# A change to a kernel

A Trainium2 kernel in Tile for eight cores. Each change is traced through the code before it is run; then its result is given, and at the end why.

## The inputs

From the reference program:

~~~python
kernel_name = 'mk_decoder_preln_d1_seqx_r8_5a46d4'
~~~

The reference program's inputs, by name, type and shape, before any split over the cores:

~~~text
x: bfloat16 [32, 128, 128]
ctx_1024: bfloat16 [32, 128, 128]
L0_attn_W_attn: bfloat16 [384, 128]
L0_attn_b_attn: bfloat16 [384]
L0_attn_W_proj: bfloat16 [128, 128]
L0_attn_b_proj: bfloat16 [128]
L0_xattn_Wk: bfloat16 [128, 128]
L0_xattn_Wv: bfloat16 [128, 128]
L0_xattn_bv: bfloat16 [128]
L0_xattn_Wq: bfloat16 [128, 128]
L0_xattn_bq: bfloat16 [128]
L0_xattn_Wo: bfloat16 [128, 128]
L0_xattn_bo: bfloat16 [128]
L0_ffn_router_w: bfloat16 [8, 128]
L0_ffn_w_gate: bfloat16 [8, 128, 256]
L0_ffn_w_up: bfloat16 [8, 128, 256]
L0_ffn_w_down: bfloat16 [8, 256, 128]
L0_ffn_sw_gate: bfloat16 [128, 256]
L0_ffn_sw_up: bfloat16 [128, 256]
L0_ffn_sw_down: bfloat16 [256, 128]
L0_ffn_gate_w: bfloat16 [1, 128]
~~~

## The kernel

This version passes the check below. Parts that the changes do not touch are left out, as marked.

~~~python
import numpy as np
from contextlib import ExitStack
import concourse.bass as bass
import concourse.tile as tile
from concourse import mybir
from concourse.kernels.custom_comms.mesh import tile_mesh_allgather_device
F32 = mybir.dt.float32
I32 = mybir.dt.int32
BF = mybir.dt.bfloat16
FH = mybir.dt.float16
ALU = mybir.AluOpType
ACT = mybir.ActivationFunctionType
AX = mybir.AxisListType
ENG = mybir.EngineType
B, T, C, NH, HD, E, F = 4, 128, 128, 16, 8, 8, 256
G, GB = 2, 2
GT = GB * T
SC1 = float(1.0 / np.sqrt(HD))
SC2 = float(1.0 / np.sqrt(C))
LATE_ROUTER = 7000.0
BEFORE_SILU = 9000.0
RD_LO, RD_HI = 1e-30, 1e28
def input_shard_spec():
    s = (("core_a", "core_b", "hbm"), None, None)
    return {"x": s, "ctx_1024": s}
def _consts():
# ... lines 27 to 31 left out
    frep = np.tile(f.T, (NH, 1)).astype(np.float32)
# ... lines 33 to 44 left out
    def __init__(self, eng, dur, fn, deps, uses):
        self.engs = eng if isinstance(eng, tuple) else (eng,)
        self.durs = dur if isinstance(dur, tuple) else (dur,)
        self.fns = fn if isinstance(fn, tuple) else (fn,)
        self.uses, self.deps = uses, list(dict.fromkeys(d for d in deps if d is not None))
        self.end = self.start = self.prio = None
        self.eng, self.dur, self.fn = self.engs[0], min(self.durs), self.fns[0]
class Psum:
    def __init__(self, pool, tag, shape, dt, name):
        self.args, self.tag, self.pool, self.t, self.users, self.held = (shape, dt, name), tag, pool, None, [], False
        self.last = None
    def __getitem__(self, key):
        if self.t is None:
            shape, dt, name = self.args
            self.t = self.pool.tile(shape, dt, name=name, tag=self.tag)
        return self.t[key]
class Plan:
    HOP = {"PE": 197.0, "ACT": 155.0, "DVE": 165.0, "POOL": 170.0, "DMA": 0.0}
    SAME = {"PE": 3.0, "ACT": 143.0, "DVE": 127.0, "POOL": 130.0, "DMA": 0.0}
    LOOK = 30.0
    SPARE = 1.5
    WARM_AT = 1500.0
    def __init__(self, slots):
        self.ops, self.slots = [], slots
        self.warm_end = self.warm_fn = None
    def op(self, eng, dur, fn, deps=(), uses=(), bias=0.0, after=0.0):
        o = Op(eng, dur, fn, list(deps), list(uses))
        o.bias, o.after, o.idx = bias, after, len(self.ops)
        for u in o.uses:
            u.users.append(o)
        self.ops.append(o)
        return o
# ... lines 77 to 82 left out
        def prio(o):
            if o.prio is None:
                o.prio = o.dur + max([self.HOP[o.eng] * 0.7 + prio(n) for n in succ[o]], default=0.0)
            return o.prio
# ... lines 87 to 156 left out
def kernel(tc: tile.TileContext, ins: dict, outs: list) -> None:
# ... lines 158 to 162 left out
    V, S, PE, GP = nc.vector, nc.scalar, nc.tensor, nc.gpsimd
    with ExitStack() as es:
        P = es.enter_context(tc.tile_pool(name="persist", bufs=1))
        W = es.enter_context(tc.tile_pool(name="work", bufs=2))
        PM = es.enter_context(tc.psum_pool(name="ps_b", bufs=6))
        PA = es.enter_context(tc.psum_pool(name="ps_acc", bufs=1))
        PD = es.enter_context(tc.psum_pool(name="ps_warm", bufs=1))
        def load(eng, shape, dt, src, name):
            t = P.tile(shape, dt, name=name)
            eng.dma_start(out=t[:], in_=src)
            return t
        x_sb = P.tile([128, B, C], BF, name="x_sb")
# ... lines 175 to 179 left out
        ones = P.tile([128, 128], BF, name="ones")
        GP.memset(ones[:], 1.0)
        ih = P.tile([128, 128], FH, name="ih")
        ib = P.tile([128, 128], BF, name="ib")
# ... lines 184 to 190 left out
        wqx = P.tile([128, C + 1], BF, name="wqx")
# ... lines 192 to 199 left out
        rw = P.tile([9, C], BF, name="rw")
        nc.sync.dma_start(out=rw[0:8, :], in_=ins["L0_ffn_router_w"][:])
        nc.sync.dma_start(out=rw[8:9, :], in_=ins["L0_ffn_gate_w"][:])
        wg = P.tile([128, 9, F], BF, name="wg")
        wu = P.tile([128, 9, F], BF, name="wu")
        wd = P.tile([128, 9, 2, C], BF, name="wd")
# ... lines 206 to 208 left out
        nc.sync.dma_start(out=wu[:, 8, :], in_=ins["L0_ffn_sw_up"][:])
        nc.sync.dma_start(out=wd[:, 0:8, :, :], in_=ins["L0_ffn_w_down"][:].rearrange("e (k p) d -> p e k d", p=128))
        nc.sync.dma_start(out=wd[:, 8, :, :], in_=ins["L0_ffn_sw_down"][:].rearrange("(k p) d -> p k d", p=128))
        shf = load(nc.sync, [128, 2 * GB * C], FH, sh_d[:, :], "shf")
        pmat_t = P.tile([128, 2, T // 2], BF, name="pmat_t")
        GP.affine_select(out=pmat_t[:], in_=ones[:].rearrange("k (j p) -> k j p", j=2), pattern=[[-1, 2], [-2, T // 2]],
                         compare_op=ALU.is_equal, fill=0.0, base=0, channel_multiplier=1)
        tri_t = P.tile([128, 2, T // 2], BF, name="tri_t")
# ... lines 217 to 219 left out
        eps = P.tile([128, 1], F32, name="eps")
        V.memset(eps[:], 1e-5)
        vaug = P.tile([128, B, NH, HD + 1], FH, name="vaug")
        V.memset(vaug[:], 1.0)
        v2 = P.tile([128, B, C + 1], BF, name="v2")
# ... lines 225 to 227 left out
        def sb(shape, dt, name):
            return P.tile(shape, dt, name=name)
        def pm_(shape, dt, name):
            return Psum(PM, "b", shape, dt, name)
        PL = Plan({"b": 6, "y": 1, "d": 1})
        lean = [0.0]
        def op1(*a, **k):
            k["bias"] = k.get("bias", 0.0) + lean[0]
            return PL.op(*a, **k)
        op = op1
# ... lines 238 to 244 left out
        def norm(src, srcdep, dst, name, uses=(), eng="DVE", durs=(200, 223), newton=False):
            st, mv, rs = sb([128, 6], F32, "st" + name), sb([128, 2], F32, "mv" + name), sb([128, 1], F32, "rs" + name)
            a = op("DVE", durs[0], lambda: V.bn_stats(out=st[:], in_=src()), [srcdep], uses)
            m = a = op("DVE", 75, lambda: V.bn_aggr(out=mv[:], in_=st[:]), [a])
            if newton:
                ve, t = sb([128, 1], F32, "ve" + name), sb([128, 1], F32, "tn" + name)
                pl = lambda f, a: op("POOL", 148, f, [a], bias=-3000.0)
                a = pl(lambda: GP.tensor_scalar(out=ve[:], in0=mv[:, 1:2], scalar1=1e-5, scalar2=None, op0=ALU.add), a)
                a = pl(lambda: GP.tensor_scalar(out=rs[:].bitcast(I32), in0=ve[:].bitcast(I32), scalar1=-0.5, scalar2=1597463007.0,
                                                op0=ALU.mult, op1=ALU.add), a)
                for _ in range(3):
                    a = pl(lambda: GP.tensor_tensor(out=t[:], in0=rs[:], in1=rs[:], op=ALU.mult), a)
                    a = pl(lambda: GP.tensor_tensor(out=t[:], in0=t[:], in1=ve[:], op=ALU.mult), a)
                    a = pl(lambda: GP.tensor_scalar(out=t[:], in0=t[:], scalar1=-0.5, scalar2=1.5, op0=ALU.mult, op1=ALU.add), a)
                    a = pl(lambda: GP.tensor_tensor(out=rs[:], in0=rs[:], in1=t[:], op=ALU.mult), a)
            else:
                a = op("ACT", 188, lambda: S.activation(out=rs[:], in_=mv[:, 1:2], func=ACT.Ln, bias=eps[:]), [a])
                a = op("ACT", 94, lambda: S.activation(out=rs[:], in_=rs[:], func=ACT.Exp, scale=-0.5), [a])
                exps.append(a)
            E_ = V if eng == "DVE" else GP
            return op(eng, durs[1], lambda: E_.tensor_scalar(out=dst, in0=src(), scalar1=mv[:, 0:1], scalar2=rs[:], op0=ALU.subtract, op1=ALU.mult), [a, m], uses)
        def evac(dst, src, deps, uses, dur=(158, 131), **k):
            return op(("ACT", "DVE"), dur, (lambda: S.copy(out=dst, in_=src()), lambda: V.tensor_copy(out=dst, in_=src())), deps, uses, **k)
        def transp(dst, src, dep, name):
            tp = pm_([128, T], FH, "tp" + name)
            a = op("PE", 70, lambda: PE.transpose(tp[:], src, ih[:]), [dep, did], [tp])
            return evac(dst, lambda: tp[:], [a], [tp])
        exps, lates = [], []
        yb = [Psum(PA, "y", [128, NH, 16], F32, f"y{b}") for b in range(B)]
        wT_ps = pm_([128, 3, C], BF, "wT_ps")
        wT = sb([128, 4, C], BF, "wT")
        a = None
        for i in range(3):
            a = op("PE", 70, lambda i=i: PE.transpose(wT_ps[:, i, :], wat[:, i, :], ib[:]), [dwat, did], [wT_ps])
        owT = evac(wT[:, 0:3, :], lambda: wT_ps[:], [a], [wT_ps], (371, 460))
        qm, kT, xT = [sb([128, 4, T], FH, f"qm{b}") for b in range(B)], [sb([128, T], FH, f"kT{b}") for b in range(B)], [sb([128, T], FH, f"xT{b}") for b in range(B)]
        oq, ok_, ov_ = [None] * B, [None] * B, [None] * B
        def qkv(b):
            xn = sb([128, C], FH, f"xn1_{b}")
            pool = b >= 2
            a = norm(lambda: x_sb[:, b, :], dx[b], xn[:], f"a{b}", eng="POOL" if pool else "DVE", durs=(202, 763 if pool else 223))
            x_ = transp(xT[b][:], xn[:], a, f"a{b}")
            ps = pm_([128, 3, T], F32, f"qkv{b}")
            a = op("PE", 70, lambda: PE.matmul(ps[:, 1], lhsT=wT[:, 1, :], rhs=xT[b][:], start=True, stop=True), [x_, owT], [ps])
            a = op("PE", 70, lambda: PE.matmul(ps[:, 0], lhsT=wT[:, 0, :], rhs=xT[b][:].rearrange("c (p j) -> c j p", j=2), start=True, stop=True), [a], [ps])
            a = op("PE", 70, lambda: PE.matmul(ps[:, 2], lhsT=xT[b][:], rhs=wT[:, 2, :], start=True, stop=True), [a], [ps])
            ok_[b] = op("DVE", 263, lambda: V.scalar_tensor_tensor(out=kT[b][:], in0=ps[:, 1], scalar=batt[:, 1:2], in1=frep, op0=ALU.add, op1=ALU.mult), [a, dcf], [ps])
            oq[b] = op("DVE", 663, lambda: V.scalar_tensor_tensor(out=qm[b][:], in0=ps[:, 0].unsqueeze(1).to_broadcast([128, 4, T]), scalar=batt[:, 0:1], in1=fq,
                                                                  op0=ALU.add, op1=ALU.mult), [a, dcf], [ps])
            ov_[b] = evac(vaug[:, b, :, 0:HD], lambda: ps[:, 2].rearrange("k (h d) -> k h d", h=NH), [a], [ps], (158, 200))
        oav = [None] * B
        def attn(b):
            prev, spss, scores = [], [pm_([128, 4, T], F32, f"s{b}{j}") for j in range(4)], []
            for j0 in range(0, 4, 2):
                def score(j0=j0):
                    for j in (j0, j0 + 1):
                        PE.matmul(spss[j][:], lhsT=kT[b][32 * j:32 * j + 32, :], rhs=qm[b][32 * j:32 * j + 32, :, :], start=True, stop=True)
                scores += [op("PE", 260, score, [oq[b], ok_[b]], spss[j0:j0 + 2])] * 2
            for j in range(4):
                sps = spss[j]
                pt, pm = sb([128, 4, T], BF, f"pt{b}{j}"), sb([128, 4, T], BF, f"pm{b}{j}")
                a = op("ACT", 478, lambda sps=sps, pt=pt: S.activation(out=pt[:], in_=sps[:], func=ACT.Exp, scale=SC1), [scores[j]], [sps])
                exps.append(a)
                a = op(("POOL", "DVE"), (607, 335), (
                    lambda pt=pt, pm=pm: GP.affine_select(
# ... lines 310 to 312 left out
                def av(j=j, pm=pm):
                    for hh in range(4):
                        h = j * 4 + hh
                        PE.matmul(yb[b][:, h, 0:HD + 1], lhsT=pm[:, hh, :], rhs=vaug[:, b, h, :], start=True, stop=True)
                prev.append(op("PE", 110, av, [a, ov_[b]], [yb[b]]))
            oav[b] = prev
        bp4, mb, kpT = sb([1, C], BF, "bp4"), sb([128, 2 * C + 1], BF, "mb"), sb([128, B, T], FH, "kpT")
        ctxT, bk, rwT, bo = sb([128, B + 1, T], BF, "ctxT"), sb([128, B], F32, "bk"), sb([128, 9], BF, "rwT"), sb([128, C], F32, "bo")
        def prep():
            r = {}
# ... lines 323 to 325 left out
            bps = pm_([1, C], F32, "bps")
            a = op("PE", 70, lambda: PE.matmul(bps[:], lhsT=batt[:, 2:3], rhs=wT[:, 3, :], start=True, stop=False), [a], [bps])
            a = op("PE", 70, lambda: PE.matmul(bps[:], lhsT=ones[0:1, 0:1], rhs=bprow[:], start=False, stop=True), [a, drow], [bps])
            r["bp"] = evac(bp4[:], lambda: bps[:], [a], [bps], (158, 198))
            ctp = pm_([128, B + 1, T], BF, "ctp")
            def tps():
                for b in range(B):
                    PE.transpose(ctp[:, b, :], ctx_sb[:, b, :], ib[:])
                PE.transpose(ctp[:, B, :], wox[:], ib[:])
# ... lines 335 to 340 left out
            b2s = pm_([128, C], F32, "b2s")
            a = op("PE", 70, lambda: PE.matmul(b2s[:], lhsT=bvx[:].to_broadcast([128, 128]), rhs=ctxT[:, B, :], start=True, stop=False), [oc], [b2s])
            a = op("PE", 70, lambda: PE.matmul(b2s[:], lhsT=ones[0:1, :], rhs=borow[:], start=False, stop=True), [a, drow], [b2s])
            ob = evac(bo[:], lambda: b2s[:], [a], [b2s], (158, 198))
            kps = pm_([128, B, T], F32, "kps")
# ... lines 346 to 348 left out
            def vm():
                for b in range(B):
                    PE.matmul(v2ps[:, b, :], lhsT=ctxT[:, b, :], rhs=mb[:, C + 1:2 * C + 1], start=True, stop=True)
            a = op("PE", 240, vm, [om], [v2ps])
            r["v"] = op("DVE", 602, lambda: V.tensor_tensor(out=v2[:, :, 0:C], in0=v2ps[:], in1=bo[:].unsqueeze(1).to_broadcast([128, B, C]), op=ALU.add), [a, ob], [v2ps])
            bkps = pm_([128, B + 8], F32, "bkps")
            def bm():
                for b in range(B):
                    PE.matmul(bkps[:, b:b + 1], lhsT=ctxT[:, b, :], rhs=mb[:, C:C + 1], start=True, stop=True)
# ... lines 358 to 362 left out
            return r
        x2 = [sb([128, C], F32, f"x2_{b}") for b in range(B)]
        x2h = [sb([128, C], FH, f"x2h_{b}") for b in range(B)]
        xn3 = [sb([128, C], FH, f"xn3_{b}") for b in range(B)]
        n3T = [sb([128, GB, T], FH, f"n3T_{g}") for g in range(G)]
        D = [sb([128, 9, T], FH, f"D_{b}") for b in range(B)]
        rds = [sb([128, GB, NH + 1], F32, f"rds_{g}") for g in range(G)]
        ch = [{} for _ in range(B)]
        y_, yT_, x1_, xn2_, n2T_, p2_, cw_ = ([sb([128] + sh, dt, f"{n}{b}") for b in range(B)] for n, sh, dt in (
            ("y", [NH, HD], FH), ("yT", [T], FH), ("x1", [C], F32), ("xn2", [C], FH), ("n2T", [T], FH), ("p2", [T], BF), ("cw", [9], FH)))
        mx_, nm_, ez_, dn_, kp_, tl_, gt_ = ([sb([128, w], F32, f"{n}{b}") for b in range(B)] for n, w in (
            ("mx", 8), ("nm", 1), ("ez", 9), ("dn", 2), ("keep", 8), ("tl", 8), ("gt", 1)))
        def chain(b, r):
            g, i, late, c = b // GB, b % GB, b >= GB, ch[b]
            y, yT, x1, xn2, n2T, p2, cw = y_[b], yT_[b], x1_[b], xn2_[b], n2T_[b], p2_[b], cw_[b]
            mx, nm, ez, dn, keep, tl, gt = mx_[b], nm_[b], ez_[b], dn_[b], kp_[b], tl_[b], gt_[b]
            rd = rds[g][:, i, 0:NH]
            a = op("DVE", 165, lambda: V.reciprocal(out=rd, in_=yb[b][:, :, HD]), oav[b], [yb[b]])
            a = op("DVE", 202, lambda: V.tensor_tensor(out=y[:], in0=yb[b][:, :, 0:HD], in1=rd.unsqueeze(2).to_broadcast([128, NH, HD]), op=ALU.mult), [a], [yb[b]])
            x1p = pm_([128, C], F32, f"x1p{b}")
            t = transp(yT[:], y[:].rearrange("q h d -> q (h d)"), a, f"y{b}")
            def res():
                PE.matmul(x1p[:], lhsT=pmat, rhs=x_sb[:, b, :], start=True, stop=False)
                PE.matmul(x1p[:], lhsT=ones[0:1, 0:T], rhs=bp4[:], start=False, stop=False)
            a = op("PE", 125, res, [a, r["bp"]], [x1p])
            a = op("PE", 70, lambda: PE.matmul(x1p[:], lhsT=yT[:], rhs=wT[:, 3, :], start=False, stop=True), [t, a], [x1p])
            n = norm(lambda: x1p[:], a, xn2[:], f"b{b}", [x1p], durs=(198, 319))
            ox1 = evac(x1[:], lambda: x1p[:], [a], [x1p], (158, 198))
            a = transp(n2T[:], xn2[:], n, f"b{b}")
            s2 = pm_([128, T], F32, f"s2_{b}")
            a = op("PE", 70, lambda: PE.matmul(s2[:], lhsT=kpT[:, b, :], rhs=n2T[:], start=True, stop=True), [a, r["k"]], [s2])
            a = op("ACT", 251, lambda: S.activation(out=p2[:], in_=s2[:], func=ACT.Exp, bias=bk[:, b:b + 1], scale=SC2), [a, r["bk"]], [s2])
            exps.append(a)
            o2 = pm_([128, C + 1], F32, f"o2_{b}")
            a = op("PE", 70, lambda: PE.matmul(o2[:], lhsT=p2[:], rhs=v2[:, b, :], start=True, stop=True), [a, r["v"]], [o2])
            rd2 = rds[g][:, i, NH:NH + 1]
            c["rd"] = a = op("DVE", 71, lambda: V.reciprocal(out=rd2, in_=o2[:, C:C + 1]), [a], [o2])
            a = op("DVE", 263, lambda: V.scalar_tensor_tensor(out=x2[b][:], in0=o2[:, 0:C], scalar=rd2, in1=x1[:], op0=ALU.mult, op1=ALU.add), [a, ox1], [o2])
            lean[0] += LATE_ROUTER if late else 0.0
            c["x2h"] = op(("POOL", "ACT"), (230, 170), (lambda: GP.tensor_copy(out=x2h[b][:], in_=x2[b][:]), lambda: S.copy(out=x2h[b][:], in_=x2[b][:])), [a])
            c["xn3"] = a = norm(lambda: x2[b][:], a, xn3[b][:], f"c{b}", durs=(202, 256), newton=b == 3)
            c["n3T"] = a = transp(n3T[g][:, i, :], xn3[b][:], a, f"c{b}")
            lg = pm_([128, 16], F32, f"lg{b}")
            l = op("PE", 20, lambda: PE.matmul(lg[:, 0:9], lhsT=n3T[g][:, i, :], rhs=rwT[:], start=True, stop=True), [a, r["rw"]], [lg])
            m = op("DVE", 73, lambda: V.max(out=mx[:], in_=lg[:, 0:8]), [l], [lg])
            if late:
                a = op("DVE", 70, lambda: V.tensor_scalar(out=nm[:], in0=mx[:, 0:1], scalar1=-0.5, scalar2=None, op0=ALU.mult), [m])
                h = op("ACT", 60, lambda: S.activation(out=gt[:], in_=lg[:, 8:9], func=ACT.Tanh, scale=0.5), [l], [lg])
                a = op("ACT", 151, lambda: S.activation(out=tl[:], in_=lg[:, 0:8], func=ACT.Tanh, scale=0.5, bias=nm[:]), [a], [lg])
                lates.extend([h, a])
                k = op("DVE", 70, lambda: V.tensor_scalar(out=keep[:], in0=tl[:], scalar1=-1.0, scalar2=1.0, op0=ALU.mult, op1=ALU.add), [a])
                k = op("DVE", 75, lambda: V.reciprocal(out=keep[:], in_=keep[:]), [k])
                a = op("DVE", 75, lambda: V.scalar_tensor_tensor(out=ez[:, 0:8], in0=tl[:], scalar=1.0, in1=keep[:], op0=ALU.add, op1=ALU.mult), [k])
                h = op("DVE", 70, lambda: V.tensor_scalar(out=cw[:, 8:9], in0=gt[:], scalar1=0.5, scalar2=0.5, op0=ALU.mult, op1=ALU.add), [h])
            else:
                a = op("DVE", 70, lambda: V.tensor_scalar(out=nm[:], in0=mx[:, 0:1], scalar1=-1.0, scalar2=None, op0=ALU.mult), [m])
                h = op("ACT", 60, lambda: S.activation(out=ez[:, 8:9], in_=lg[:, 8:9], func=ACT.Exp, scale=-1.0), [l], [lg])
                a = op("ACT", 151, lambda: S.activation(out=ez[:, 0:8], in_=lg[:, 0:8], func=ACT.Exp, bias=nm[:]), [a], [lg])
                exps.extend([h, a])
                h = op("DVE", 69, lambda: V.tensor_scalar(out=dn[:, 1:2], in0=ez[:, 8:9], scalar1=1.0, scalar2=None, op0=ALU.add), [h])
                h = op("DVE", 75, lambda: V.reciprocal(out=gt[:], in_=dn[:, 1:2]), [h])
                h = op("DVE", 69, lambda: V.tensor_copy(out=cw[:, 8:9], in_=gt[:]), [h])
            s = op("DVE", 77, lambda: V.tensor_reduce(out=dn[:, 0:1], in_=ez[:, 0:8], axis=AX.X, op=ALU.add), [a])
            k = op("DVE", 138, lambda: V.scalar_tensor_tensor(out=keep[:], in0=lg[:, 0:8], scalar=mx[:, 1:2], in1=ez[:, 0:8], op0=ALU.is_ge, op1=ALU.mult), [a], [lg])
            s = op("DVE", 75, lambda: V.reciprocal(out=dn[:, 0:1], in_=dn[:, 0:1]), [s])
            a = op("DVE", 100, lambda: V.tensor_scalar(out=cw[:, 0:8], in0=keep[:], scalar1=dn[:, 0:1], scalar2=None, op0=ALU.mult), [k, s])
            c["D"] = []
            for lo in range(0, 9, 2):
                hi = min(lo + 2, 9)
                def dv(lo=lo, hi=hi):
                    for e in range(lo, hi):
                        V.tensor_scalar(out=D[b][:, e, :], in0=ih[:], scalar1=cw[:, e:e + 1], scalar2=None, op0=ALU.mult)
                c["D"].append(op(("POOL", "DVE"), (351 if hi - lo == 2 else 220, 163 * (hi - lo)), (lambda lo=lo, hi=hi: GP.affine_select(
                    out=D[b][:, lo:hi, :], in_=cw[:, lo:hi].unsqueeze(2).to_broadcast([128, hi - lo, T]), pattern=[[0, hi - lo], [-1, T]],
                    compare_op=ALU.is_equal, fill=0.0, base=0, channel_multiplier=1), dv), [a, h]))
        def ffn_parts(g, accv, n3, x3, Dv):
            def res():
                for b in range(GB):
                    for j in range(2):
                        PE.matmul(accv[:, j, :], lhsT=shf[:, (2 * b + j) * 128:(2 * b + j + 1) * 128], rhs=x2h[g * GB + b][:],
                                  start=(b == 0 and j == 0), stop=False, skip_group_check=True)
            def gate(e, gp):
                for k in range(2):
                    PE.matmul(gp[:, k, :], lhsT=wg[:, e, k * 128:(k + 1) * 128], rhs=n3T[g][:].rearrange("c b (j p) -> c j b p", j=2), start=True, stop=True)
            def xp(e0, ne, xps):
                for b in range(GB):
                    PE.matmul(xps[:, 0:ne, b, :], lhsT=xn3[g * GB + b][:], rhs=D[g * GB + b][:, e0:e0 + ne, :], start=True, stop=True)
            def upm(e, i, up, xc):
                for k in range(2):
                    PE.matmul(up[:, k, :], lhsT=wu[:, e, k * 128:(k + 1) * 128], rhs=xc[:, i, :].rearrange("c (b j p) -> c j b p", b=GB, j=2), start=True, stop=True)
            def down(e, hT):
                for j in range(2):
                    for k in range(2):
                        PE.matmul(accv[:, j, :], lhsT=hT[:, k, 128 * j:128 * j + 128], rhs=wd[:, e, k, :], start=False, stop=(e == 8 and k == 1), skip_group_check=True)
            return res, gate, xp, upm, down
        acc = [Psum(*((PA, "y"), (PD, "d"))[g], [128, 2, C], F32, f"acc{g}") for g in range(G)]
        sg = [[sb([128, 2, GT], BF, f"sg{g}{e}") for e in range(9)] for g in range(G)]
        hT = [[sb([128, 2, GT], BF, f"hT{g}{e}") for e in range(9)] for g in range(G)]
        xc = [[sb([128, 2, GT], FH, f"xc{g}{p}") for p in range(5)] for g in range(G)]
        osg = [[None] * 9 for _ in range(G)]
        table, down_, first_gate = [], [None] * G, []
        def gates(g, es):
            _, gate, _, _, _ = ffn_parts(g, acc[g], None, None, None)
            deps = [ch[g * GB + b].get("n3T") for b in range(GB)] if op is op1 else []
            for e in es:
                gp = Psum(PM, "b", [128, 2, GT], F32, f"gp{g}{e}")
                a = op("PE", 270, lambda e=e, gp=gp: gate(e, gp), deps + (table if g or e > 1 else []), [gp])
                first_gate.append(a)
                osg[g][e] = op("ACT", 478, lambda e=e, gp=gp: S.activation(out=sg[g][e][:], in_=gp[:], func=ACT.Silu), [a] + table, [gp])
        def experts(g):
            res, _, xp, upm, down = ffn_parts(g, acc[g], None, None, None)
            first = op is op1
            cs = [ch[g * GB + b] for b in range(GB)]
            last = op("PE", 270, res, [c["x2h"] for c in cs] if first else [], [acc[g]])
            for e0 in range(0, 9, 2):
                ne = min(2, 9 - e0)
                xps = pm_([128, 2, GB, T], F32, f"xps{g}{e0}")
                a = op("PE", 270, lambda e0=e0, ne=ne, xps=xps: xp(e0, ne, xps),
                       [c["D"][e0 // 2] for c in cs] + [c["xn3"] for c in cs] if first else [], [xps])
                x_ = evac(xc[g][e0 // 2][:, 0:ne], lambda ne=ne, xps=xps: xps[:, 0:ne].rearrange("p e b t -> p e (b t)"), [a], [xps], (478, 602) if ne == 2 else (291, 335))
                for i in range(ne):
                    e = e0 + i
                    up = pm_([128, 2, GT], F32, f"up{g}{e}")
                    a = op("PE", 270, lambda e=e, i=i, up=up: upm(e, i, up, xc[g][e // 2]), [x_] + (table if g or e else []), [up])
                    a = op("DVE", 602, lambda e=e, up=up: V.tensor_tensor(out=hT[g][e][:], in0=up[:], in1=sg[g][e][:], op=ALU.mult), [a, osg[g][e]], [up])
                    last = op("PE", 270, lambda e=e: down(e, hT[g][e]), [a, last], [acc[g]])
            down_[g] = last
        flm, fle, fli = sb([128, 2], F32, "flm"), sb([128, 8, 2], F32, "fle"), sb([1, 1], I32, "fli")
        def flags():
            n = GB * (NH + 1)
            ok, okb = sb([128, G, n], F32, "ok"), sb([128, G, n], BF, "okb")
            lo = {"bias": -3e4}
            a = op("POOL", 60, lambda: GP.memset(flm[:], 0.0), **lo)
            last = []
            for g in range(G):
                dv = rds[g][:].rearrange("p b n -> p (b n)")
                a = op("DVE", 86, lambda g=g, dv=dv: V.tensor_scalar(out=ok[:, g], in0=dv, scalar1=RD_LO, scalar2=None, op0=ALU.is_ge), [ch[g * GB + b]["rd"] for b in range(GB)], **lo)
                last.append(op("DVE", 104, lambda g=g, dv=dv: V.scalar_tensor_tensor(out=okb[:, g], in0=dv, scalar=RD_HI, in1=ok[:, g], op0=ALU.is_le, op1=ALU.mult), [a], **lo))
            cnt = pm_([128, G * n], F32, "cnt")
            a = op("PE", 60, lambda: PE.matmul(cnt[:], lhsT=ones[:], rhs=okb[:].rearrange("p g n -> p (g n)"), start=True, stop=True), last, [cnt], **lo)
            a = op("DVE", 130, lambda: V.tensor_reduce(out=flm[:, 0:1], in_=cnt[:], axis=AX.X, op=ALU.add), [a], [cnt], **lo)
            return op("POOL", 100, lambda: tile_mesh_allgather_device(tc, fle[:], flm[:], "R p f -> S p R f", replica_groups=[list(range(8))]), [a] + [d for c in ch for d in c["D"] + [c["x2h"]]])
        def flag_read():
            tot = sb([1, 1], F32, "tot")
            V.tensor_reduce(out=tot[:], in_=fle[0:1, :, 0], axis=AX.X, op=ALU.add)
            V.tensor_scalar(out=fli[:], in0=tot[:], scalar1=8.0 * 128 * G * GB * (NH + 1) - 0.5, scalar2=None, op0=ALU.is_lt)
        def exact_group(g):
            for b in range(g * GB, g * GB + GB):
                yx = PM.tile([128, NH, 16], F32, name="yx", tag="b")
                tps = PM.tile([128, T], BF, name="tps", tag="b")
                PE.transpose(tps[:], tri, ib[:])
                neg = W.tile([128, T], F32, name="neg", tag="neg")
                V.tensor_scalar(out=neg[:], in0=tps[:], scalar1=-1.0, scalar2=1e30, op0=ALU.add, op1=ALU.mult)
                for j in range(4):
                    sps = PM.tile([128, 4, T], F32, name="spx", tag="b")
                    for h in range(4):
                        PE.matmul(sps[:, h, :], lhsT=qm[b][32 * j:32 * j + 32, h, :], rhs=kT[b][32 * j:32 * j + 32, :], start=True, stop=True)
                    sm = W.tile([128, 4, T], F32, name="sm", tag="sm", bufs=1)
                    V.tensor_tensor(out=sm[:], in0=sps[:], in1=neg[:].unsqueeze(1).to_broadcast([128, 4, T]), op=ALU.add)
                    mxx = W.tile([128, 4], F32, name="mxx", tag="mxx")
                    V.tensor_reduce(out=mxx[:], in_=sm[:], axis=AX.X, op=ALU.max)
                    V.tensor_tensor(out=sm[:], in0=sm[:], in1=mxx[:].unsqueeze(2).to_broadcast([128, 4, T]), op=ALU.subtract)
                    pt = W.tile([128, 4, T], BF, name="ptx", tag="ptx")
                    S.activation(out=pt[:], in_=sm[:], func=ACT.Exp, scale=SC1)
                    tpx = PM.tile([128, 4, T], BF, name="tpx", tag="b")
                    for hh in range(4):
                        PE.transpose(tpx[:, hh, :], pt[:, hh, :], ib[:])
                    pm = W.tile([128, 4, T], BF, name="pmx", tag="pmx")
                    V.tensor_copy(out=pm[:], in_=tpx[:])
                    for hh in range(4):
                        h = j * 4 + hh
                        PE.matmul(yx[:, h, 0:HD + 1], lhsT=pm[:, hh, :], rhs=vaug[:, b, h, :], start=True, stop=True)
                i = b % GB
                rd = W.tile([128, NH], F32, name="rd", tag="rd")
                V.reciprocal(out=rd[:], in_=yx[:, :, HD])
                V.tensor_tensor(out=y_[b][:], in0=yx[:, :, 0:HD], in1=rd[:].unsqueeze(2).to_broadcast([128, NH, HD]), op=ALU.mult)
                def tr(dst, src):
                    tp = PM.tile([128, T], FH, name="tpe", tag="b")
                    PE.transpose(tp[:], src, ih[:])
                    V.tensor_copy(out=dst, in_=tp[:])
                def nrm(dst, src):
                    st, mv, rs = (W.tile([128, w], F32, name="e" + n, tag="e" + n) for n, w in (("st", 6), ("mv", 2), ("rs", 1)))
                    V.bn_stats(out=st[:], in_=src)
                    V.bn_aggr(out=mv[:], in_=st[:])
                    S.activation(out=rs[:], in_=mv[:, 1:2], func=ACT.Ln, bias=eps[:])
                    S.activation(out=rs[:], in_=rs[:], func=ACT.Exp, scale=-0.5)
                    V.tensor_scalar(out=dst, in0=src, scalar1=mv[:, 0:1], scalar2=rs[:], op0=ALU.subtract, op1=ALU.mult)
                tr(yT_[b][:], y_[b][:].rearrange("q h d -> q (h d)"))
                x1p = PM.tile([128, C], F32, name="x1pe", tag="b")
                PE.matmul(x1p[:], lhsT=pmat, rhs=x_sb[:, b, :], start=True, stop=False)
                PE.matmul(x1p[:], lhsT=ones[0:1, 0:T], rhs=bp4[:], start=False, stop=False)
                PE.matmul(x1p[:], lhsT=yT_[b][:], rhs=wT[:, 3, :], start=False, stop=True)
                nrm(xn2_[b][:], x1p[:])
                S.copy(out=x1_[b][:], in_=x1p[:])
                tr(n2T_[b][:], xn2_[b][:])
                s2 = PM.tile([128, T], F32, name="s2e", tag="b")
                PE.matmul(s2[:], lhsT=n2T_[b][:], rhs=kpT[:, b, :], start=True, stop=False)
                PE.matmul(s2[:], lhsT=mb[:, C:C + 1].to_broadcast([128, T]), rhs=ctxT[:, b, :], start=False, stop=True)
                m2 = W.tile([128, 1], F32, name="m2", tag="m2")
                V.tensor_reduce(out=m2[:], in_=s2[:], axis=AX.X, op=ALU.max)
                V.tensor_scalar(out=m2[:], in0=m2[:], scalar1=-SC2, scalar2=None, op0=ALU.mult)
                pq = W.tile([128, T], BF, name="pq", tag="pq")
                S.activation(out=pq[:], in_=s2[:], func=ACT.Exp, bias=m2[:], scale=SC2)
                pqT = PM.tile([128, T], BF, name="pqT", tag="b")
                PE.transpose(pqT[:], pq[:], ib[:])
                V.tensor_copy(out=p2_[b][:], in_=pqT[:])
                o2 = PM.tile([128, C + 1], F32, name="o2e", tag="b")
                PE.matmul(o2[:], lhsT=p2_[b][:], rhs=v2[:, b, :], start=True, stop=True)
                rd2 = W.tile([128, 1], F32, name="rd2", tag="rd2")
                V.reciprocal(out=rd2[:], in_=o2[:, C:C + 1])
                V.scalar_tensor_tensor(out=x2[b][:], in0=o2[:, 0:C], scalar=rd2[:], in1=x1_[b][:], op0=ALU.mult, op1=ALU.add)
                V.tensor_copy(out=x2h[b][:], in_=x2[b][:])
                nrm(xn3[b][:], x2[b][:])
                tr(n3T[g][:, i, :], xn3[b][:])
                lg = PM.tile([128, 16], F32, name="lge", tag="b")
                mx, nm, ez, dn, keep, cw = mx_[b], nm_[b], ez_[b], dn_[b], kp_[b], cw_[b]
                PE.matmul(lg[:, 0:9], lhsT=n3T[g][:, i, :], rhs=rwT[:], start=True, stop=True)
                V.max(out=mx[:], in_=lg[:, 0:8])
                V.tensor_scalar(out=nm[:], in0=mx[:, 0:1], scalar1=-1.0, scalar2=None, op0=ALU.mult)
                S.activation(out=ez[:, 0:8], in_=lg[:, 0:8], func=ACT.Exp, bias=nm[:])
                S.activation(out=ez[:, 8:9], in_=lg[:, 8:9], func=ACT.Exp, scale=-1.0)
                V.tensor_scalar(out=dn[:, 1:2], in0=ez[:, 8:9], scalar1=1.0, scalar2=None, op0=ALU.add)
                V.tensor_reduce(out=dn[:, 0:1], in_=ez[:, 0:8], axis=AX.X, op=ALU.add)
                V.reciprocal(out=dn[:], in_=dn[:])
                V.scalar_tensor_tensor(out=keep[:], in0=lg[:, 0:8], scalar=mx[:, 1:2], in1=ez[:, 0:8], op0=ALU.is_ge, op1=ALU.mult)
                V.tensor_scalar(out=cw[:, 0:8], in0=keep[:], scalar1=dn[:, 0:1], scalar2=None, op0=ALU.mult)
                V.tensor_copy(out=cw[:, 8:9], in_=dn[:, 1:2])
                for e in range(9):
                    V.tensor_scalar(out=D[b][:, e, :], in0=ih[:], scalar1=cw[:, e:e + 1], scalar2=None, op0=ALU.mult)
            res, gate, xp, upm, down = ffn_parts(g, acc[g], None, None, None)
            res()
            for e in range(9):
                gp = PM.tile([128, 2, GT], F32, name="gpe", tag="b")
                gate(e, gp)
                sge = W.tile([128, 2, GT], BF, name="sge", tag="sge")
                S.activation(out=sge[:], in_=gp[:], func=ACT.Silu)
                xps = PM.tile([128, 2, GB, T], F32, name="xpe", tag="b")
                xp(e, 1, xps)
                xce = W.tile([128, 1, GT], FH, name="xce", tag="xce")
                V.tensor_copy(out=xce[:], in_=xps[:, 0:1].rearrange("p e b t -> p e (b t)"))
                up = PM.tile([128, 2, GT], F32, name="upe", tag="b")
                upm(e, 0, up, xce)
                he = W.tile([128, 2, GT], BF, name="he", tag="he")
                V.tensor_tensor(out=he[:], in0=up[:], in1=sge[:], op=ALU.mult)
                down(e, he)
        mine = [sb([128, 2, C], BF, f"mine{g}") for g in range(G)]
        every = [sb([128, 8, GT], BF, f"every{g}") for g in range(G)]
        def send(g):
            tile_mesh_allgather_device(tc, every[g][:], mine[g][:].rearrange("p j d -> p (j d)"), "R p f -> S p R f", replica_groups=[list(range(8))])
            ov = out[:].rearrange("(r g b) t d -> g r (b t d)", r=8, g=G)[g].rearrange("r (p f) -> p r f", p=128)
            for i, eng in enumerate((nc.sync, nc.sync if g == 0 else nc.scalar)):
                eng.dma_start(out=ov[:, 4 * i:4 * i + 4, :], in_=every[g][:, 4 * i:4 * i + 4, :])
        for b in range(B):
            lean[0] = 600.0 * (B - 1 - b)
            qkv(b)
# ... lines 618 to 623 left out
        lean[0] = 0.0
        table.append(op("ACT", 1283, lambda: S.preload_act_table_set("silu_and_others"), exps))
        for o in lates:
            o.deps.append(table[0])
        early, todo = set(), list(exps)
        while todo:
            o = todo.pop()
            if o not in early:
                early.add(o)
                o.bias += BEFORE_SILU
                todo += o.deps
        lean[0] = 6000.0
        gates(0, range(9))
        experts(0)
        lean[0] = 0.0
        gates(1, range(9))
        experts(1)
        exch = [flags()]
        d = op("DVE", 335, lambda: V.tensor_copy(out=mine[0][:], in_=acc[0][:]), [down_[0]], [acc[0]], bias=1e5)
        exch.append(op("POOL", 100, lambda: send(0), [d, exch[0]]))
        d = [op("DVE", 200, lambda: V.tensor_copy(out=mine[1][:, 0, :], in_=acc[1][:, 0, :]), [down_[1]], [acc[1]]),
             op("ACT", 200, lambda: S.copy(out=mine[1][:, 1, :], in_=acc[1][:, 1, :]), [down_[1]], [acc[1]])]
        exch.append(op("POOL", 100, lambda: send(1), d + [exch[1]]))
        wps_ = PD.tile([128, 128], F32, name="warm", tag="d")
        PL.warm_fn = lambda: PE.matmul(wps_[:], lhsT=ones[:], rhs=ones[:], start=True, stop=True)
        PL.warm_end = first_gate[0]
        seq = PL.order()
        cut = seq.index(exch[0])
        assert all(o.eng != "POOL" or o in exch for o in seq[cut:])
        with tc.manual_schedule(engines={ENG.PE, ENG.Activation, ENG.DVE, ENG.Pool}):
            for o in seq[:cut]:
                if o.fn is not None:
                    o.fn()
        with tc.manual_schedule(engines={ENG.PE, ENG.Activation, ENG.DVE}):
            for o in seq[cut:]:
                if o.fn is not None:
                    o.fn()
        flag_read()
        bad = nc.values_load(fli[:], engines=[ENG.PE, ENG.Activation, ENG.DVE, ENG.Pool, ENG.SP])
        with tc.If(bad > 0, preferred_fallthrough_block=False):
            for g in range(G):
                exact_group(g)
                V.tensor_copy(out=mine[g][:], in_=acc[g][:])
                send(g)
~~~

## The check

Each version is built for the chip and then run in the instruction-level simulator with its race detector on. The run must end, and the outputs must be finite and agree with the reference within bounds. A version can fail by a data race, a semaphore race, a deadlock, NaN or inf, wrong values, a read of memory that it has not written, or a refusal by the build. The simulator fills memory that was never written with NaN and refuses most reads of bytes that still belong to an earlier tile. Tile gives a tile its slot at its first write; tiles of one tag take their slots in the order in which the code first writes them, while other ready work may be reordered; a deadlock over slots is found when the kernel is built.

## Change 1, to the kernel above

~~~diff
--- before.py
+++ after.py
@@ -405,23 +405,14 @@
             lg = pm_([128, 16], F32, f"lg{b}")
             l = op("PE", 20, lambda: PE.matmul(lg[:, 0:9], lhsT=n3T[g][:, i, :], rhs=rwT[:], start=True, stop=True), [a, r["rw"]], [lg])
             m = op("DVE", 73, lambda: V.max(out=mx[:], in_=lg[:, 0:8]), [l], [lg])
-            if late:
-                a = op("DVE", 70, lambda: V.tensor_scalar(out=nm[:], in0=mx[:, 0:1], scalar1=-0.5, scalar2=None, op0=ALU.mult), [m])
-                h = op("ACT", 60, lambda: S.activation(out=gt[:], in_=lg[:, 8:9], func=ACT.Tanh, scale=0.5), [l], [lg])
-                a = op("ACT", 151, lambda: S.activation(out=tl[:], in_=lg[:, 0:8], func=ACT.Tanh, scale=0.5, bias=nm[:]), [a], [lg])
-                lates.extend([h, a])
-                k = op("DVE", 70, lambda: V.tensor_scalar(out=keep[:], in0=tl[:], scalar1=-1.0, scalar2=1.0, op0=ALU.mult, op1=ALU.add), [a])
-                k = op("DVE", 75, lambda: V.reciprocal(out=keep[:], in_=keep[:]), [k])
-                a = op("DVE", 75, lambda: V.scalar_tensor_tensor(out=ez[:, 0:8], in0=tl[:], scalar=1.0, in1=keep[:], op0=ALU.add, op1=ALU.mult), [k])
-                h = op("DVE", 70, lambda: V.tensor_scalar(out=cw[:, 8:9], in0=gt[:], scalar1=0.5, scalar2=0.5, op0=ALU.mult, op1=ALU.add), [h])
-            else:
-                a = op("DVE", 70, lambda: V.tensor_scalar(out=nm[:], in0=mx[:, 0:1], scalar1=-1.0, scalar2=None, op0=ALU.mult), [m])
-                h = op("ACT", 60, lambda: S.activation(out=ez[:, 8:9], in_=lg[:, 8:9], func=ACT.Exp, scale=-1.0), [l], [lg])
-                a = op("ACT", 151, lambda: S.activation(out=ez[:, 0:8], in_=lg[:, 0:8], func=ACT.Exp, bias=nm[:]), [a], [lg])
-                exps.extend([h, a])
-                h = op("DVE", 69, lambda: V.tensor_scalar(out=dn[:, 1:2], in0=ez[:, 8:9], scalar1=1.0, scalar2=None, op0=ALU.add), [h])
-                h = op("DVE", 75, lambda: V.reciprocal(out=gt[:], in_=dn[:, 1:2]), [h])
-                h = op("DVE", 69, lambda: V.tensor_copy(out=cw[:, 8:9], in_=gt[:]), [h])
+            a = op("DVE", 70, lambda: V.tensor_scalar(out=nm[:], in0=mx[:, 0:1], scalar1=-0.5, scalar2=None, op0=ALU.mult), [m])
+            h = op("ACT", 60, lambda: S.activation(out=gt[:], in_=lg[:, 8:9], func=ACT.Tanh, scale=0.5), [l], [lg])
+            a = op("ACT", 151, lambda: S.activation(out=tl[:], in_=lg[:, 0:8], func=ACT.Tanh, scale=0.5, bias=nm[:]), [a], [lg])
+            lates.extend([h, a])
+            k = op("DVE", 70, lambda: V.tensor_scalar(out=keep[:], in0=tl[:], scalar1=-1.0, scalar2=1.0, op0=ALU.mult, op1=ALU.add), [a])
+            k = op("DVE", 75, lambda: V.reciprocal(out=keep[:], in_=keep[:]), [k])
+            a = op("DVE", 75, lambda: V.scalar_tensor_tensor(out=ez[:, 0:8], in0=tl[:], scalar=1.0, in1=keep[:], op0=ALU.add, op1=ALU.mult), [k])
+            h = op("DVE", 70, lambda: V.tensor_scalar(out=cw[:, 8:9], in0=gt[:], scalar1=0.5, scalar2=0.5, op0=ALU.mult, op1=ALU.add), [h])
             s = op("DVE", 77, lambda: V.tensor_reduce(out=dn[:, 0:1], in_=ez[:, 0:8], axis=AX.X, op=ALU.add), [a])
             k = op("DVE", 138, lambda: V.scalar_tensor_tensor(out=keep[:], in0=lg[:, 0:8], scalar=mx[:, 1:2], in1=ez[:, 0:8], op0=ALU.is_ge, op1=ALU.mult), [a], [lg])
             s = op("DVE", 75, lambda: V.reciprocal(out=dn[:, 0:1], in_=dn[:, 0:1]), [s])
@@ -439,7 +430,7 @@
             def res():
                 for b in range(GB):
                     for j in range(2):
-                        PE.matmul(accv[:, j, :], lhsT=shf[:, (2 * b + j) * 128:(2 * b + j + 1) * 128], rhs=x2h[g * GB + b][:],
+                        PE.matmul(accv[j][:, j, :], lhsT=shf[:, (2 * b + j) * 128:(2 * b + j + 1) * 128], rhs=x2h[g * GB + b][:],
                                   start=(b == 0 and j == 0), stop=False, skip_group_check=True)
             def gate(e, gp):
                 for k in range(2):
@@ -450,12 +441,12 @@
             def upm(e, i, up, xc):
                 for k in range(2):
                     PE.matmul(up[:, k, :], lhsT=wu[:, e, k * 128:(k + 1) * 128], rhs=xc[:, i, :].rearrange("c (b j p) -> c j b p", b=GB, j=2), start=True, stop=True)
-            def down(e, hT):
-                for j in range(2):
+            def down(e, hT, js=(0, 1)):
+                for j in js:
                     for k in range(2):
-                        PE.matmul(accv[:, j, :], lhsT=hT[:, k, 128 * j:128 * j + 128], rhs=wd[:, e, k, :], start=False, stop=(e == 8 and k == 1), skip_group_check=True)
+                        PE.matmul(accv[j][:, j, :], lhsT=hT[:, k, 128 * j:128 * j + 128], rhs=wd[:, e, k, :], start=False, stop=(e == 8 and k == 1), skip_group_check=True)
             return res, gate, xp, upm, down
-        acc = [Psum(*((PA, "y"), (PD, "d"))[g], [128, 2, C], F32, f"acc{g}") for g in range(G)]
+        acc = [[Psum(PA, "y", [128, 2, C], F32, "acc0")] * 2, [Psum(PD, "d", [128, 2, C], F32, "acc10"), Psum(PA, "y", [128, 2, C], F32, "acc11")]]
         sg = [[sb([128, 2, GT], BF, f"sg{g}{e}") for e in range(9)] for g in range(G)]
         hT = [[sb([128, 2, GT], BF, f"hT{g}{e}") for e in range(9)] for g in range(G)]
         xc = [[sb([128, 2, GT], FH, f"xc{g}{p}") for p in range(5)] for g in range(G)]
@@ -473,7 +464,7 @@
             res, _, xp, upm, down = ffn_parts(g, acc[g], None, None, None)
             first = op is op1
             cs = [ch[g * GB + b] for b in range(GB)]
-            last = op("PE", 270, res, [c["x2h"] for c in cs] if first else [], [acc[g]])
+            last = op("PE", 270, res, [c["x2h"] for c in cs] if first else [], list(dict.fromkeys(acc[g])))
             for e0 in range(0, 9, 2):
                 ne = min(2, 9 - e0)
                 xps = pm_([128, 2, GB, T], F32, f"xps{g}{e0}")
@@ -485,8 +476,11 @@
                     up = pm_([128, 2, GT], F32, f"up{g}{e}")
                     a = op("PE", 270, lambda e=e, i=i, up=up: upm(e, i, up, xc[g][e // 2]), [x_] + (table if g or e else []), [up])
                     a = op("DVE", 602, lambda e=e, up=up: V.tensor_tensor(out=hT[g][e][:], in0=up[:], in1=sg[g][e][:], op=ALU.mult), [a, osg[g][e]], [up])
-                    last = op("PE", 270, lambda e=e: down(e, hT[g][e]), [a, last], [acc[g]])
-            down_[g] = last
+                    if g and e == 8:
+                        down_[g] = [op("PE", 135, lambda e=e, j=j: down(e, hT[g][e], (j,)), [a, last], [acc[g][j]]) for j in range(2)]
+                    else:
+                        last = op("PE", 270, lambda e=e: down(e, hT[g][e]), [a, last], list(dict.fromkeys(acc[g])))
+                        down_[g] = [last] * 2
         flm, fle, fli = sb([128, 2], F32, "flm"), sb([128, 8, 2], F32, "fle"), sb([1, 1], I32, "fli")
         def flags():
             n = GB * (NH + 1)
@@ -506,6 +500,7 @@
             tot = sb([1, 1], F32, "tot")
             V.tensor_reduce(out=tot[:], in_=fle[0:1, :, 0], axis=AX.X, op=ALU.add)
             V.tensor_scalar(out=fli[:], in0=tot[:], scalar1=8.0 * 128 * G * GB * (NH + 1) - 0.5, scalar2=None, op0=ALU.is_lt)
+        mine = [sb([128, 2, C], BF, f"mine{g}") for g in range(G)]
         def exact_group(g):
             for b in range(g * GB, g * GB + GB):
                 yx = PM.tile([128, NH, 16], F32, name="yx", tag="b")
@@ -589,7 +584,8 @@
                 V.tensor_copy(out=cw[:, 8:9], in_=dn[:, 1:2])
                 for e in range(9):
                     V.tensor_scalar(out=D[b][:, e, :], in0=ih[:], scalar1=cw[:, e:e + 1], scalar2=None, op0=ALU.mult)
-            res, gate, xp, upm, down = ffn_parts(g, acc[g], None, None, None)
+            accx = PM.tile([128, 2, C], F32, name="accx", tag="b")
+            res, gate, xp, upm, down = ffn_parts(g, [accx, accx], None, None, None)
             res()
             for e in range(9):
                 gp = PM.tile([128, 2, GT], F32, name="gpe", tag="b")
@@ -605,7 +601,7 @@
                 he = W.tile([128, 2, GT], BF, name="he", tag="he")
                 V.tensor_tensor(out=he[:], in0=up[:], in1=sge[:], op=ALU.mult)
                 down(e, he)
-        mine = [sb([128, 2, C], BF, f"mine{g}") for g in range(G)]
+            V.tensor_copy(out=mine[g][:], in_=accx[:])
         every = [sb([128, 8, GT], BF, f"every{g}") for g in range(G)]
         def send(g):
             tile_mesh_allgather_device(tc, every[g][:], mine[g][:].rearrange("p j d -> p (j d)"), "R p f -> S p R f", replica_groups=[list(range(8))])
@@ -639,10 +635,10 @@
         gates(1, range(9))
         experts(1)
         exch = [flags()]
-        d = op("DVE", 335, lambda: V.tensor_copy(out=mine[0][:], in_=acc[0][:]), [down_[0]], [acc[0]], bias=1e5)
+        d = op("DVE", 335, lambda: V.tensor_copy(out=mine[0][:], in_=acc[0][0][:]), down_[0], [acc[0][0]], bias=1e5)
         exch.append(op("POOL", 100, lambda: send(0), [d, exch[0]]))
-        d = [op("DVE", 200, lambda: V.tensor_copy(out=mine[1][:, 0, :], in_=acc[1][:, 0, :]), [down_[1]], [acc[1]]),
-             op("ACT", 200, lambda: S.copy(out=mine[1][:, 1, :], in_=acc[1][:, 1, :]), [down_[1]], [acc[1]])]
+        d = [op("ACT", 158, lambda: S.copy(out=mine[1][:, 0, :], in_=acc[1][0][:, 0, :]), [down_[1][0]], [acc[1][0]]),
+             op("DVE", 200, lambda: V.tensor_copy(out=mine[1][:, 1, :], in_=acc[1][1][:, 1, :]), [down_[1][1]], [acc[1][1]])]
         exch.append(op("POOL", 100, lambda: send(1), d + [exch[1]]))
         wps_ = PD.tile([128, 128], F32, name="warm", tag="d")
         PL.warm_fn = lambda: PE.matmul(wps_[:], lhsT=ones[:], rhs=ones[:], start=True, stop=True)
@@ -663,5 +659,4 @@
         with tc.If(bad > 0, preferred_fallthrough_block=False):
             for g in range(G):
                 exact_group(g)
-                V.tensor_copy(out=mine[g][:], in_=acc[g][:])
                 send(g)
~~~

### Trace

1. Hunks in order.
- Router: the `if late / else` goes; all four batches now use the Tanh form. It touches `mx`, `nm`, `gt`, `tl`, `keep`, `ez`, `dn`, `cw`, `lg` (tag "b"), and the lists `lates` and `exps`.
- `ffn_parts.res`: output `accv[:, j, :]` becomes `accv[j][:, j, :]`; the flags are unchanged.
- `down`: gains `js`, and its output is `accv[j][:, j, :]`.
- `acc`: group 0 is one "y" tile listed twice; group 1 is `acc10` (pool `PD`, tag "d") and `acc11` (pool `PA`, tag "y").
- `experts`: `uses` lists; the last down of group 1 is split into two ops; `down_[g]` is a list.
- `mine` moves above `exact_group`.
- `exact_group`: `accx` (tag "b") replaces `acc[g]`, and the copy to `mine[g]` moves inside.
- Final evacuations: group 0 on DVE; group 1 half 0 on ACT from `acc10`, half 1 on DVE from `acc11`.
- The copy inside the `If` is removed.

2. Router arithmetic. With z = lg - max, `tl` = tanh(0.5·lg - 0.5·max) = tanh(z/2), because `nm` is -0.5·max and scale is 0.5. Then `keep` = 1/(1 - tl) and `ez` = (tl + 1)/(1 - tl) = e^z. For the maximum, tl = 0 and ez = 1. The gate is 0.5·tanh(l/2) + 0.5 = sigmoid(l), which matches the removed 1/(1 + e^-l). Since z ≤ 0, 1 - tl lies between 1 and 2, so no division by zero occurs. Every tile is written before it is read: `tl_` and `gt_` exist for all b. The values agree.

3. Is a wait lost with the removed `else`? `h` is still bound to the op that writes `cw[:, 8:9]`, and the D ops keep `[a, h]`. `dn[:, 1:2]` is no longer written on this path; the remaining readers use only `dn[:, 0:1]`. `exact_group` writes `dn[:, 1:2]` itself before its reciprocal over `dn[:]`. Nothing is left unwritten.

4. Could the table dependency form a cycle? `for o in lates: o.deps.append(table[0])` now makes batches 0 and 1 wait for the Silu table, and `table` depends on `exps`. The exps are attention, `s2` and the Ln/Exp pairs of the norms; none of these depends on D or `cw`. There is no graph cycle.

5. Could the "b" slots run out before the table? Batches 0 and 1 now hold `lg0` and `lg1` until after the table. `gates(0)` lets e = 0 and e = 1 run early (`if g or e > 1`), so `gp00` and `gp01` may also hold slots: 4 of 6. Chain 3 still needs `x1p` plus a transpose tile, which are 2 slots. If `lg2` takes one as well, 5 are held. The ancestors of `exps` get `o.bias += BEFORE_SILU`, which is 9000, but the rule in `order` that grants slots is left out. This stays an open possibility, not a finding.

6. Lists and handles. `acc[0]` is `[X]*2`, and `dict.fromkeys` reduces it to one use, so `users` does not get a double entry. `down_[0]` is `[last]*2`, passed as deps, and `Op` removes duplicates. `acc[0][0][:]` goes through `Psum.__getitem__`. For group 1, e = 8, the two ops call `down(..., (0,))` and `down(..., (1,))`, each with k = 0, 1, so every half gets all its products. `a, last` still refers to the e = 7 down. The lists hold.

7. Slots of tag "y". `PA` has one buffer: `y0`..`y3`, `acc0`, then `acc11`. The group 1 `res` op uses both tiles, so it must come after the copy of `acc0` into `mine[0]`, whose deps are group 0's downs. None of these depends on group 1's `res` or downs, so the wait resolves. `acc10` follows the warm tile in "d", the position the old `acc1` had.

8. Accumulation flags, group 0. In `res`, `start=(b == 0 and j == 0)`:
- trip (b=0, j=0): start=True into columns 0..127 of the "y" bank. The Trainium skill's PSUM page says the first matmul clears the written-bits of the whole 2 KiB bank over the quadrants it writes, and then its own output bits are set.
- trip (0, 1): start=False, columns 128..255; the bits are clear, so it overwrites and sets them.
- trips (1, 0) and (1, 1): they accumulate.
The tile is 2·128·4 = 1024 bytes, one bank. The single start suffices here. After all downs, the bits of columns 0..255 are set and the data is group 0's result.

9. Accumulation flags, group 1. `accv[0]` is `acc10` in "d" and `accv[1]` is `acc11` in "y": two banks.
- trip (0, 0): start=True into `acc10` columns 0..127, which clears only the "d" bank.
- trip (0, 1): start=False into `acc11[:, 1, :]`, columns 128..255 of the "y" bank.
Who clears the "y" bank between `acc0` and this write? The candidates are `res` (no start for j = 1), `down` (`start=False` everywhere), and the evacuation `V.tensor_copy(out=mine[0][:], in_=acc[0][0][:])`, a VectorE read. The same PSUM page says that only TensorE instructions change these bits. No start reaches that bank after `acc0`'s.

10. What trip (0, 1) then does: columns 128..255 of "y" have their bits set by `acc0`'s j = 1 matmuls at the same offset, since both tiles have shape [128, 2, C] in the one slot. The matmul therefore adds. It adds onto group 0's finished half 1, still in PSUM because the evacuation only read it. Trip (1, 1) and nine downs (18 matmuls) then add on top. `acc11[:, 1, :]` ends as group 1's half 1 plus group 0's half 1, for every element, on each core.

11. Would anything catch this earlier? `skip_group_check=True` is on both matmul calls, so the group check is off. The stale values are finite float32. The add happens inside an accumulating write, which makes the new tile own the bytes before the DVE copy reads them; a simulator that counts the add as a read of an earlier tile would refuse it instead. That remains a minor alternative.

12. Does the wrong half reach the output? `V.tensor_copy(out=mine[1][:, 1, :], in_=acc[1][1][:, 1, :])` takes it, and `send(1)` gathers and stores it. The flag test counts only `rds`, so `bad` does not react. Decoder outputs with the residual included are of order one, and half of each group 1 output carries another row's full output on top.

13. `exact_group`: `[accx, accx]` is one bank, where the single start is enough. `accx` holds one of six "b" slots while `gpe`, `xpe` and `upe` rotate; `yx` is already held across several tiles in the same way. `mine` is defined before its use. The `If` path closes without a fault.

14. Group 1 evacuation: ACT reads bank "d" and DVE reads bank "y", after their own down ops. The banks differ, so there is no collision.

15. Ranking. The missing start for the second bank of group 1 is met on every schedule that completes and gives finite, wrong numbers. Slot starvation in the unseen `order` is only possible, and a refusal of the stale accumulate is less likely. The forecast is wrong values in half 1 of group 1.

Verdict before the run: it gives wrong values (chance of passing: 4 in 100).

### Result

The version read memory that it had not written, or went out of bounds.

~~~text
concourse.bass_interp.WorkerFailure: Worker process crashed during simulation: 1 (exit code 1), 3 (exit code 1), 4 (exit code 1), 6 (exit code 1), 7 (exit code 1), 8 (exit code 1)
Worker 1 raised RuntimeError: Attempt to read data for psum tensor acc11_1230 (id: 110) accessed memory that's potentially conflicting with
- acc0_881 (line 59, id: 61)
(The other workers' errors are in this exception's `raised`, and on stderr.)
~~~

## Trying a fix

Steps 9 to 11 found it: `acc11_1230` (id 110) adds onto written-bits that `acc0_881` (line 59, id 61) left in the "y" bank, and the simulator refuses that read. Worker 1's text alone is printed. `res` must supply one start per distinct bank.

~~~diff
--- before.py
+++ after.py
@@ -432,5 +432,5 @@
                     for j in range(2):
                         PE.matmul(accv[j][:, j, :], lhsT=shf[:, (2 * b + j) * 128:(2 * b + j + 1) * 128], rhs=x2h[g * GB + b][:],
-                                  start=(b == 0 and j == 0), stop=False, skip_group_check=True)
+                                  start=(b == 0 and (j == 0 or accv[1] is not accv[0])), stop=False, skip_group_check=True)
             def gate(e, gp):
                 for k in range(2):
~~~

Group 1 now starts `acc10` and `acc11` once each, so both first matmuls overwrite. Group 0 and `accx` list one tile twice, keep a single start, and do not clear half 0's bits. No tile, slot or dependency is added. The run got as far as `acc11`, which speaks against slot starvation in the unseen `order`. The split downs, the evacuations and the numbers after them are still unproven, but they hold on reading. A pass is expected. Chance of passing: 90 in 100.

The patched version passed the check.

The run confirms that a separate start for `acc11` removes the refusal and that the split downs and evacuations give values within bounds; the patched version was not run on a chip. The patch cures the fault: the new start clears the written-bits of the second bank, and no order is added. Nothing of the change is given up. Nothing printed shows whether the run entered the `If`, so the `accx` path is not proven.

## Why change 1 failed

The rule is in the PSUM page of the Trainium skill: a start clears the written-bits of its own bank only, and a matmul without one adds where a bit is still set. Before the change both halves of each group lay in one tile and one bank, so the single start at b = 0, j = 0 served both.

A chip would be harmed: by the page's rule, group 0's half 1 is added into group 1's half 1, finite and without an error (not run).

The trace in hindsight. Steps 8 to 10 reached the cause and its arithmetic. Step 11 went wrong: it says the accumulating write "makes the new tile own the bytes before the DVE copy reads them" and calls the refusal "a minor alternative". The add is itself a read, and it comes with the first write. The check states that the simulator "refuses most reads of bytes that still belong to an earlier tile", and step 10 had already shown that the bits are set. Together these give a refusal before any value can be compared. Steps 12 and 15 then followed wrong values to the output and ranked them first.

Step 6 is loose where it says that "`a, last` still refers to the e = 7 down": only `last` does, while `a` is the multiply that writes `hT[g][8]`. Its conclusion stands.

Step 5's question about "b" slots needs the part of `order` left out. The patch does not touch the router, and the patched version passes, so that fear did not come true under this check.

To carry over. When one accumulator is split over several PSUM tiles, check that in each bank the first matmul carries `start=True`, or that VectorE sets the accumulator there to zero first. Where a start is missing and the slot's earlier tile left the bits set, expect this simulator to refuse the add as a read of that tile before any wrong value is compared.
